# A change to a kernel

A Trainium2 kernel in raw Bass. Each change is traced through the code before it is run; then its result is given, and at the end why.

## The inputs

From the reference program:

~~~python
kernel_name = 'mk_seq_preln_d1_jaxref_r4_7a8758'
~~~

The reference program's inputs, by name, type and shape:

~~~text
L0_attn_x_bld: float32 [2, 2048, 256]
L0_attn_Wq: float32 [256, 16, 64]
L0_attn_Wkv_down: float32 [256, 64]
L0_attn_Wk_up: float32 [64, 16, 64]
L0_attn_Wv_up: float32 [64, 16, 64]
L0_attn_Wout: float32 [16, 64, 256]
L0_ffn_router_W: float32 [2, 256, 6]
L0_ffn_router_b: float32 [2, 6]
L0_ffn_gate_bias: float32 [2, 6]
L0_ffn_exp_Wup: float32 [6, 256, 256]
L0_ffn_exp_bup: float32 [6, 256]
L0_ffn_exp_Wg: float32 [6, 256, 256]
L0_ffn_exp_bg: float32 [6, 256]
L0_ffn_exp_Wdown: float32 [6, 256, 256]
L0_ffn_exp_bdown: float32 [6, 256]
L0_ffn_share_Wup: float32 [256, 512]
L0_ffn_share_bup: float32 [512]
L0_ffn_share_Wg: float32 [256, 256]
L0_ffn_share_bg: float32 [256]
L0_ffn_share_Wdown: float32 [256, 256]
L0_ffn_share_bdown: float32 [256]
L0_ffn_norm_w: float32 [2, 256]
~~~

## The kernel

This version passes the check below. Parts that the changes do not touch are left out, as marked.

~~~python
from contextlib import ExitStack
import numpy as np
import concourse.bass as bass
from concourse import mybir
F32 = mybir.dt.float32
F32R = mybir.dt.float32r
ALU = mybir.AluOpType
ACT = mybir.ActivationFunctionType
AX = mybir.AxisListType
P = 128
B, L, D = 2, 2048, 256
H, HD, LD = 16, 64, 64
E, I = 6, 256
NE = 8
ROUNDS = 2
DT = D // P
BLK = 512
TPB = BLK // P
QB = L // BLK
KT = L // P
PAIRS = H // 2
# ... lines 22 to 25 left out
DMA = 16
# ... lines 27 to 39 left out
    for n, after in zip(numbers, numbers[1:] + [None]):
# ... lines 41 to 82 left out
def build_attention(nc, T, w, y_dram, recip_rows, zero_rows, x_slots, m_kept, n_kept):
    with ExitStack() as ctx:
        def sb(name, shape, dt=F32):
            return ctx.enter_context(nc.sbuf_tensor(name, shape, dt))
        names = ["qk_in0", "qk_in1", "vo_in", "wd_in", "blank", "shapes", "zero_set", "zero_stored",
                 "m_made", "m_hi", "m_lo", "n_made", "n_hi", "n_lo", "wd_hi", "wd_lo",
                 "loaded0", "loaded1", "loaded2", "loaded3",
                 "stats", "mean", "var", "rstd",
                 "x_normed",
                 "turned",
                 "x_hi", "x_lo",
# ... lines 94 to 121 left out
        S = {n: ctx.enter_context(nc.semaphore("a_" + n)) for n in names}
# ... lines 123 to 126 left out
        both = sb("pr", [P, KT * D])
# ... lines 128 to 138 left out
        st, mv, rs, ve = (y[:, i, 0:KT * n].rearrange("p (t n) -> p t n", n=n)
                          for i, n in enumerate((6, 2, 1, 1)))
        st_next, mv_next = sb("st_next", [P, 2, 6]), sb("mv_next", [P, TPB, 2])
        with ExitStack() as first:
            wq, wo, wk, _, wv = (first.enter_context(nc.sbuf_tensor(n, [HD, H, d], F32))
                                 for n, d in (("wq", D), ("wo", D), ("wk", LD), ("apart", LD), ("wv", LD)))
        ph = sb("ph", [P, RING, BLK], F32R)
        pl = sb("pl", [P, RING, BLK], F32R)
        qa.append(sb("q_parts1", [P, L], F32R))
        qc.append(sb("q_row1", [LD + 1, L], F32R))
        wd = q_raw[:, 0:DT * LD].rearrange("p (t c) -> p t c", t=DT)
        zero = y[:, 2:4, BLK - ZERO // 2:BLK]
        x_v = [w["x"][b].rearrange("(t p) d -> p t d", p=P) for b in range(B)]
        ps, xh, xl, khs, kls, vas, vcs = (T[k] for k in ("ps", "xt_hi", "xt_lo", "k_hi", "k_lo", "v_hi", "v_lo"))
# ... lines 153 to 159 stand in the diff
            return START_JOBS.index(("proj", qb))
        def first_row_job(qb):
            return START_JOBS.index(("row", qb))
        def first_max_steps(g):
            steps = [m for m in range(STEPS) if MAX_STEPS[m][0] // TPB == g]
            return steps[:TPB], steps[TPB:]
        def jobs_at(s, p):
            return [(JOBS_BEFORE[p] + n, j) for n, j in enumerate(JOBS[p]) if j[0] == s]
        def jobs_to(p, *job):
            at = [n for n, j in enumerate(JOBS[p]) if j[1:] == job]
# ... lines 170 to 181 left out
        def block_jobs(job, s, after, p, first):
            for half in range(2):
                for qb in range(QB):
# ... lines 185 to 187 left out
                    elif at == s + 2 * STEPS and not first:
# ... lines 189 to 205 left out
        def make_lo(eng, p, s, first, sem):
# ... lines 207 to 211 left out
            eng.tensor_tensor(pl[:, s % RING, 0:w], pr[:, s % PR_RING, 0:w], f32(ph[:, s % RING, 0:w]),
                              ALU.subtract).then_inc(sem, 1)
        with nc.Block() as block:
            @block.sync
            def _(sp):
# ... lines 217 to 224 left out
                def keep(n):
                    pair, k = n // 2 % PAIRS, n % 2
                    if n < 2 * PAIRS:
                        src = f32(T[("m_hi", "m_lo")[k]][:, pair, :, :])
                        sp.dma_start(m_kept[k, pair].rearrange("p (t c) -> p t c", t=DT), src).then_inc(S["kept"], DMA)
                    else:
                        src = f32(T[("n_hi", "n_lo")[k]][:, pair, :])
# ... lines 232 to 258 left out
                def turn(p, more, first=False):
                    for half in range(2):
                        for qb in range(QB):
# ... lines 262 to 264 left out
                            elif not first:
# ... lines 266 to 278 left out
                            if (p, half, qb) == (PAIRS - 3, 1, 2):
                                load_next(1)
                            if (p, half, qb) == (PAIRS - 2, 0, 3):
                                load_next(2)
                            if (p, half, qb) == (PAIRS - 2, 1, 1):
                                load_next(3)
                def load_x(g):
                    sp.dma_start(x[:, TPB * g:TPB * (g + 1), :],
                                 x_v[0][:, TPB * g:TPB * (g + 1), :]).then_inc(S[f"loaded{g}"], DMA)
                def load_qk(n, hs):
# ... lines 289 to 300 stand in the diff
                sp.dma_start(zero_rows.rearrange("p (a n) -> p a n", a=2), zero).then_inc(S["zero_stored"], DMA)
                sp.wait_ge(S["zero_stored"], DMA)
                sp.wait_ge(S["m_lo"], 4)
                sp.wait_ge(S["n_lo"], 4)
                for p in range(TURNS):
                    turn(p, p < TURNS - 2, first=p == 0)
                store(TURNS - 1, 1, QB - 1)
                for qb in range(QB):
                    sp.wait_ge(S[f"stored{qb}"], DMA * 2 * TURNS)
# ... lines 310 to 312 left out
            def _(pe):
                def project(pair, qb, job):
                    if pair < PAIRS:
                        hi, lo = T["m_hi"][:, pair], T["m_lo"][:, pair]
                        pe.wait_ge(S["m_lo"], pair // 2 + 1)
# ... lines 318 to 322 left out
                    c = slice(BLK * qb, BLK * (qb + 1))
# ... lines 324 to 345 left out
                def scores(half, m, s, p, first, last):
# ... lines 347 to 354 left out
                    q = slice(BLK * qb + off, BLK * (qb + 1))
                    k = slice(kt * P, (kt + 1) * P)
# ... lines 357 to 379 left out
                def turn_next(g, dt, job):
                    if dt == 0:
                        pe.wait_ge(S["x_normed"], KT + TPB * (g + 1))
# ... lines 383 to 387 left out
                def latents_next(g, job):
                    pe.wait_ge(S["bank_read"], job)
                    c = slice(BLK * g, BLK * (g + 1))
# ... lines 391 to 401 left out
                def turn(p, first, last):
# ... lines 403 to 405 left out
                    for s in range(2 * STEPS):
# ... lines 407 to 410 left out
                        for job, (_, kind, head, qb) in jobs_at(s, p):
                            if kind == "row":
                                row(qb, 2 * p + head, job)
                            elif kind == "proj":
                                project(p + 1, qb, job)
                            elif kind == "turn":
                                turn_next(head, qb, job)
                            elif kind == "lat":
                                latents_next(head, job)
                            else:
                                values_next(head, job)
                        scores(half, m, s, p, first, last)
                        if s >= LAG:
# ... lines 424 to 454 stand in the diff
                    pe.wait_ge(S["x_normed"], TPB * (g + 1))
                    if g >= 2:
                        pe.wait_ge(S["x_lo"], DT * (g - 1))
                    for dt in range(DT):
                        for j in range(TPB):
                            mm = pe.transpose(ps[:, TURN_BANKS[g % 2][dt], j * P:(j + 1) * P],
                                              x[:, TPB * g + j, dt * P:(dt + 1) * P], T["ident"][:, :])
                    mm.then_inc(S["turned"], 1)
                def latents(g):
                    c = slice(BLK * g, BLK * (g + 1))
# ... lines 465 to 471 left out
                                       start=n == 0, stop=n == len(terms) - 1)
                    mm.then_inc(S["lat"], 1)
                def turn_latents(g):
                    pe.wait_ge(S["lat_copied"], g + 1)
                    for j in range(TPB):
                        t = TPB * g + j
                        mm = pe.transpose(ps[:, LAT_BANK, j * LD:(j + 1) * LD], lat[:, t * P:(t + 1) * P],
                                          T["ident"][0:LD, 0:LD])
                    mm.then_inc(S["lat_turned"], 1)
# ... lines 481 to 495 stand in the diff
                        row(g - 1, 0, first_row_job(g - 1))
                    early, late = first_max_steps(g)
                    for n, m in enumerate(early + late):
                        max_scores(0, m, g, m, 0, first=m < 2)
                        if n == 0 and g + 1 < QB:
                            start_project(g + 1)
                        if n == 1 and g + 1 < QB:
# ... lines 503 to 514 stand in the diff
                pe.wait_ge(S["k_lo"], QB)
                pe.wait_ge(S["n_lo"], 4)
                pe.wait_ge(S["filled"], 3)
                turns(pe, turn)
                for s in range(2 * STEPS - LAG, 2 * STEPS):
                    use_latents(TURNS - 1, s)
            @block.scalar
            def _(act):
                def read_queries(pair, qb, job, first=False):
                    act.wait_ge(S["bank_made"], job + 1)
# ... lines 525 to 537 left out
                def copy_queries(half, qb, read, scored):
# ... lines 539 to 542 left out
                    c = slice(BLK * qb, BLK * (qb + 1))
                    act.activation(qc[half][0:LD, c], q_raw[half * LD:(half + 1) * LD, c], ACT.Copy).then_inc(S["q_copy"], 1)
                def x_hi_next(g, dt, job):
                    act.wait_ge(S["bank_made"], job + 1)
                    act.activation(xh[:, dt, BLK * g:BLK * (g + 1)], ps[:, BANK, :], ACT.Copy).then_inc(S["x_hi"], 1)
                def latents_hi_next(g, job):
                    c = slice(BLK * g, BLK * (g + 1))
# ... lines 550 to 565 left out
                def turn(p, first, last):
                    for s in range(2 * STEPS):
# ... lines 568 to 581 left out
                        for job, (_, kind, head, jqb) in jobs_at(s, p):
                            if kind == "row":
                                read_row(2 * p + head, head % 2, jqb, job)
                            elif kind == "proj":
                                read_queries(p + 1, jqb, job)
                            elif kind == "turn":
                                x_hi_next(head, jqb, job)
                            elif kind == "lat":
# ... lines 590 to 594 left out
                def x_hi(g):
                    act.wait_ge(S["turned"], g + 1)
                    for dt in range(DT):
                        act.activation(xh[:, dt, BLK * g:BLK * (g + 1)], ps[:, TURN_BANKS[g % 2][dt], :],
                                       ACT.Copy).then_inc(S["x_hi"], 1)
                def latents_hi(g):
                    c = slice(BLK * g, BLK * (g + 1))
# ... lines 602 to 609 left out
                def m_hi(a):
                    act.wait_ge(S["m_made"], a + 1)
                    act.activation(T["m_hi"][:, 2 * a:2 * a + 2], ps[:, M_BANKS[a], :].rearrange("p (a t c) -> p a t c", a=2, t=DT),
                                   ACT.Copy, scale=SCALE).then_inc(S["m_hi"], 1)
                def n_hi(a):
                    act.wait_ge(S["n_made"], a + 1)
                    act.activation(T["n_hi"][:, 2 * a:2 * a + 2, :], ps[:, N_BANKS[a], :].rearrange("p (a c) -> p a c", c=D),
                                   ACT.Copy).then_inc(S["n_hi"], 1)
                def start_group(g):
                    if g == 0:
                        act.wait_ge(S["wd_lo"], 2)
                    read_queries(0, g, project_job(g), first=True)
                    latents_hi(g)
                    copy_queries(0, g, project_job(g) + 1, None)
# ... lines 624 to 636 stand in the diff
                    if g + 1 < QB:
# ... lines 638 to 650 stand in the diff
                    copy_queries(1, n - QB, project_job(n - QB) + 1, None)
                turns(act, turn)
                late_jobs(copy_sums, LAG + 1)
            @block.gpsimd
            def _(pool):
                def split_lo(half, qb, no, los=None):
                    if los is not None:
                        pool.wait_ge(S["lo_pool"], los)
                    c = slice(BLK * qb, BLK * (qb + 1))
                    hi, lo = slice(half * LD, (half + 1) * LD), slice((1 - half) * LD, (2 - half) * LD)
                    pool.wait_ge(S["q_hi"], no + 1)
                    pool.tensor_tensor(qa[half][lo, c], q_raw[hi, c], f32(qa[half][hi, c]),
                                       ALU.subtract).then_inc(S["q_lo"], 1)
                    pool.wait_ge(S["q_lo"], no + 1)
                def turn(p, first, last):
                    for s in range(2 * STEPS):
# ... lines 667 to 673 left out
                        if p == PAIRS - 1 and s == 0:
# ... lines 675 to 677 left out
                            fill(1)
                def rstd_next(g):
# ... lines 680 to 682 left out
                    pool.tensor_tensor(mv_next[:, :, 1:2], mv_next[:, :, 1:2], T["minus_half"][:, 0:TPB, None],
                                       ALU.pow).then_inc(S["rstd"], 1)
                def fill(seq):
                    pool.memset(f32(kls[seq][LD:LD + 1, :]), -1.0).then_inc(S["filled"], 1)
                    pool.wait_ge(S["filled"], 3 * seq + 1)
                    pool.memset(f32(vas[seq][:, :, LD:P]), 1.0).then_inc(S["filled"], 1)
                    pool.memset(f32(vcs[seq][:, :, LD:P]), 0.0).then_inc(S["filled"], 1)
                def rstd(g):
                    ts = slice(TPB * g, TPB * (g + 1))
                    pool.wait_ge(S["mean"], TPB * (g + 1))
                    pool.tensor_scalar(ve[:, ts, :], mv[:, ts, 1:2], LN_EPS, None, ALU.add).then_inc(S["var"], 1)
                    pool.wait_ge(S["var"], g + 1)
                    pool.tensor_tensor(rs[:, ts, :], ve[:, ts, :], T["minus_half"][:, 0:TPB, None],
                                       ALU.pow).then_inc(S["rstd"], 1)
                def keys_lo(g):
                    c = slice(BLK * g, BLK * (g + 1))
# ... lines 699 to 716 stand in the diff
                pool.wait_ge(S["blank"], 4)
                for mask, sign in ((T["mask_kq"], 1), (T["mask_qk"], -1)):
                    pool.affine_select(out=mask[:, :], in_=mask[:, :], compare_op=ALU.is_ge, fill=MASK,
# ... lines 720 to 735 stand in the diff
            @block.vector
            def _(dve):
                def split_hi(half, qb, read, scored):
                    dve.wait_ge(S["bank_read"], read)
                    if scored is not None:
                        dve.wait_ge(S["scored"], scored)
                    c = slice(BLK * qb, BLK * (qb + 1))
                    hi = slice(half * LD, (half + 1) * LD)
                    dve.tensor_copy(qa[half][hi, c], q_raw[hi, c]).then_inc(S["q_hi"], 1)
                def mask_scores(p, s):
# ... lines 746 to 751 left out
                def divide(p, half, qb):
                    dve.wait_ge(S["recip_in"], DMA * (8 * p + 4 * half + qb + 1))
                    dve.tensor_tensor(y[0:LD, qb, :], y[0:LD, qb, :], rec[:, qb, :], ALU.mult).then_inc(S["normed"], 1)
                def turn(p, first, last):
                    for s in range(2 * STEPS):
# ... lines 757 to 774 left out
                        for job, (_, kind, head, jqb) in jobs_at(s - 1, p) if s else jobs_at(2 * STEPS - 1, p - 1) if p else ():
                            if kind == "turn":
                                x_lo_next(head, jqb)
                            elif kind == "lat":
                                keys_lo_next(head)
                            elif kind == "value":
                                values_lo_next(head)
                def moments_next(g):
                    dve.wait_ge(S[f"loaded{g}"], 2 * DMA)
                    if g:
                        dve.wait_ge(S["x_normed"], KT + TPB * g)
# ... lines 786 to 793 left out
                def norm_next(g):
                    dve.wait_ge(S["rstd"], QB + g + 1)
                    for j in range(TPB):
                        row = x_next[:, TPB * (g % 2) + j, :]
                        dve.tensor_scalar(row, row, mv_next[:, j, 0:1], mv_next[:, j, 1:2],
                                          ALU.subtract, ALU.mult).then_inc(S["x_normed"], 1)
                def x_lo_next(g, dt):
                    dve.wait_ge(S["x_hi"], DT * (QB + g) + dt + 1)
                    o = (slice(None), dt, slice(BLK * g, BLK * (g + 1)))
                    dve.tensor_tensor(xl[o], ps[:, BANK, :], f32(xh[o]), ALU.subtract).then_inc(S["bank_read"], 1)
                def keys_lo_next(g):
                    dve.wait_ge(S["lat_copied"], QB + g + 1)
                    c = slice(BLK * g, BLK * (g + 1))
                    dve.tensor_tensor(kls[1][0:LD, c], ps[0:LD, BANK, :], f32(khs[1][0:LD, c]), ALU.subtract).then_inc(S["bank_read"], 1)
                def values_lo_next(g):
                    dve.wait_ge(S["v_hi"], QB + g + 1)
                    o = (slice(None), slice(TPB * g, TPB * (g + 1)), slice(0, LD))
                    dve.tensor_tensor(vcs[1][o], ps[:, BANK, 0:TPB * LD].rearrange("p (t c) -> p t c", c=LD),
                                      f32(vas[1][o]), ALU.subtract).then_inc(S["bank_read"], 1)
# ... lines 813 to 833 left out
                def moments(g):
                    ts = range(TPB * g, TPB * (g + 1))
                    dve.wait_ge(S[f"loaded{g}"], DMA)
                    for t in ts:
                        dve.bn_stats(st[:, t, :], x[:, t, :]).then_inc(S["stats"], 1)
                    for t in ts:
                        dve.wait_ge(S["stats"], t + 1)
                        dve.bn_aggr(mv[:, t, :], st[:, t, :]).then_inc(S["mean"], 1)
                def norm(g):
                    dve.wait_ge(S["rstd"], g + 1)
                    for t in range(TPB * g, TPB * (g + 1)):
                        dve.tensor_scalar(x[:, t, :], x[:, t, :], mv[:, t, 0:1], rs[:, t, :],
                                          ALU.subtract, ALU.mult).then_inc(S["x_normed"], 1)
                def x_lo(g):
                    for dt in range(DT):
                        dve.wait_ge(S["x_hi"], DT * g + dt + 1)
                        o = (slice(None), dt, slice(BLK * g, BLK * (g + 1)))
                        dve.tensor_tensor(xl[o], ps[:, TURN_BANKS[g % 2][dt], :], f32(xh[o]), ALU.subtract).then_inc(S["x_lo"], 1)
                def values_lo(g):
                    dve.wait_ge(S["v_hi"], g + 1)
                    o = (slice(None), slice(TPB * g, TPB * (g + 1)), slice(0, LD))
                    dve.tensor_tensor(vc[o], ps[:, LAT_BANK, 0:TPB * LD].rearrange("p (t c) -> p t c", c=LD),
                                      f32(va[o]), ALU.subtract).then_inc(S["v_lo"], 1)
                def m_lo(a):
                    dve.wait_ge(S["m_hi"], a + 1)
                    dve.scalar_tensor_tensor(out=T["m_lo"][:, 2 * a:2 * a + 2],
                                             in0=ps[:, M_BANKS[a], :].rearrange("p (a t c) -> p a t c", a=2, t=DT), scalar=SCALE,
                                             in1=f32(T["m_hi"][:, 2 * a:2 * a + 2]), op0=ALU.mult, op1=ALU.subtract).then_inc(S["m_lo"], 1)
                def n_lo(a):
                    dve.wait_ge(S["n_hi"], a + 1)
                    dve.tensor_tensor(T["n_lo"][:, 2 * a:2 * a + 2, :], ps[:, N_BANKS[a], :].rearrange("p (a c) -> p a c", c=D),
                                      f32(T["n_hi"][:, 2 * a:2 * a + 2, :]), ALU.subtract).then_inc(S["n_lo"], 1)
                moments(0)
                for half in range(2):
                    dve.wait_ge(S["wd_hi"], half + 1)
# ... lines 869 to 884 stand in the diff
                    made = first_row_job(g - 2) + 1 if g >= 2 else None
                    for m in early:
                        read_max(m, m, g, made)
                    if g + 1 < QB:
                        split_hi(0, g + 1, project_job(g + 1) + 1, None)
                    else:
# ... lines 891 to 898 stand in the diff
                    if g + 2 < QB:
# ... lines 900 to 908 stand in the diff
                late_jobs(divide, DIVIDE_AFTER)
        clear_semaphores(nc, S.values())
def shared_tensors(nc, ctx):
    def sb(name, shape, dt=F32):
        return ctx.enter_context(nc.sbuf_tensor(name, shape, dt))
    return {
        "ps": ctx.enter_context(nc.psum_tensor("ps", [P, 8, BLK], F32)),
        "ident": sb("ident", [P, P]), "minus_half": sb("minus_half", [P, TPB]),
        "nn": sb("nn", [P, 2, PAIRS, D], F32R),
    }
def attention_tensors(nc, ctx, nn):
    def sb(name, shape, dt=F32):
        return ctx.enter_context(nc.sbuf_tensor(name, shape, dt))
# ... lines 922 to 924 left out
    m_hi, m_lo = (k[:, :].rearrange("p (a t c) -> p a t c", a=PAIRS, t=DT) for k in (k_hi[1], k_lo[1]))
    n_hi, n_lo = (v[:, :, :].rearrange("p t c -> p (t c)").rearrange("p (a d) -> p a d", d=D) for v in v_next)
    return {
        "mask_kq": sb("mask_kq", [P, P]), "mask_qk": sb("mask_qk", [P, P]),
        "m_hi": m_hi, "m_lo": m_lo, "n_hi": n_hi, "n_lo": n_lo,
# ... lines 930 to 944 left out
def build_tokens(nc, W, F, w, x_v, out_v, y_v, x_slots, e_slots, acc_dram, x1_dram):
    with ExitStack() as ctx:
        names = ["small_in", "stage0", "stage1", "filled",
# ... lines 948 to 951 left out
                 "stats", "mean", "var", "rstd", "x_norm",
# ... lines 953 to 965 left out
        S = {n: ctx.enter_context(nc.semaphore("f_" + n)) for n in names}
        ps, ident = W["ps"], W["ident"]
# ... lines 968 to 974 left out
        xcur, yg, x1t, wk = F["xcur"], F["yg"], F["x1t"], F["wk"]
# ... lines 976 to 979 left out
        ss = wk[:, 0:4 * BLK].rearrange("p (k n) -> p k n", n=BLK)
        g0 = wk[:, 4 * BLK:6 * BLK].rearrange("p (m n) -> p m n", n=BLK)
        xg = wk[:, 0:4 * D].rearrange("p (k d) -> p k d", d=D)
        es = wk[:, 4 * D:6 * D].rearrange("p (k d) -> p k d", d=D)
        eg = wk[:, 6 * D:8 * D].rearrange("p (k d) -> p k d", d=D)
        eo = wk[:, 8 * D:12 * D].rearrange("p (k d) -> p k d", d=D)
# ... lines 986 to 988 left out
        full = slice(None)
# ... lines 990 to 1013 left out
        with nc.Block() as block:
            @block.sync
            def _(sp):
# ... lines 1017 to 1070 left out
                def load_acc(r):
                    if r == 0:
                        sp.wait_ge(S["acc_stored"], DMA * 8)
                    elif r == 8:
# ... lines 1075 to 1079 left out
                    elif r >= 10:
# ... lines 1081 to 1107 left out
                for n in small:
                    sp.dma_start(W[n][tuple(slice(None) for _ in W[n].shape)], w[n]).then_inc(S["small_in"], DMA)
# ... lines 1110 to 1180 left out
            def _(pe):
# ... lines 1182 to 1195 left out
                def turn(r, n):
                    if r == 8:
                        pe.wait_ge(S["t_out"], 2 * TILES)
                    elif n == 16:
                        pe.wait_ge(S["t_out"], 4 * TILES)
                    elif n == 17:
                        pe.wait_ge(S["t_glo"], 4 * TILES)
                    elif n:
# ... lines 1204 to 1227 left out
                def shared_up(r, ks):
                    for k in ks:
# ... lines 1230 to 1241 left out
                        elif r:
# ... lines 1243 to 1261 left out
                def shared_down(r):
                    if r == 8:
                        pe.wait_ge(S["t_glo"], 2 * TILES)
                    elif r == LATE[0]:
                        pe.wait_ge(S["xt_hi"], 2 * 17 + 2)
                        pe.wait_ge(S["xt_lo"], 2 * 17 + 2)
                    elif r == LATE[1]:
                        pe.wait_ge(S["xt_hi"], 2 * 16 + 2)
                        pe.wait_ge(S["xt_lo"], 2 * 16 + 2)
                    elif r:
# ... lines 1272 to 1362 left out
                def tile_up(t):
# ... lines 1364 to 1368 left out
                    tile_bias(out, t, slice(0, 2 * I))
# ... lines 1370 to 1374 left out
                def turn_gated(t):
# ... lines 1376 to 1378 left out
                    elif t < 2:
# ... lines 1380 to 1385 left out
                def tile_down(t):
# ... lines 1387 to 1396 left out
                    tile_bias(out, t, slice(2 * I, 2 * I + D))
# ... lines 1398 to 1438 left out
            def _(act):
# ... lines 1440 to 1445 left out
                def xt_hi(r):
# ... lines 1447 to 1449 left out
                    elif r < 15:
# ... lines 1451 to 1609 left out
            def _(pool):
                def y_lo_odd(r, pair):
                    pool.wait_ge(S["y_hi"], PAIRS * r + pair + 1)
                    pool.tensor_tensor(y_lo[:, pair % 4, :], y_raw[:, pair % 4, :], f32(y_hi[:, pair % 4, :]),
                                       ALU.subtract).then_inc(S["y_lo_odd"], 1)
                def rstd(r):
                    pool.wait_ge(S["var"], r + 1)
                    pool.tensor_tensor(F["rs"][:, :], F["var"][:, :], W["minus_half"][:, :], ALU.pow).then_inc(S["rstd"], 1)
                def g_lo(r):
                    for m in range(2):
                        pool.wait_ge(S["g_hi"], 2 * r + m + 1)
                        pool.tensor_tensor(gg[:, 1, m, :], g0[:, m, :], f32(gg[:, 0, m, :]), ALU.subtract).then_inc(S["g_lo"], 1)
# ... lines 1622 to 1644 left out
                def block_of(r):
                    if 10 <= r < 14:
                        rms(r - 6)
                    if r + 1 < 8:
                        rstd(r + 1)
# ... lines 1650 to 1693 left out
                pool.affine_select(out=W["earlier"][:, :, :, :], in_=W["earlier"][:, :, :, :], compare_op=ALU.is_gt, fill=0.0,
                                   base=0, pattern=[[0, TPB], [1, E], [-1, E]], channel_multiplier=0).then_inc(S["filled"], 1)
                pool.affine_select(out=W["before"][:, :], in_=W["before"][:, :], compare_op=ALU.is_gt, fill=0.0,
# ... lines 1697 to 1699 left out
                rstd(0)
# ... lines 1701 to 1719 left out
            def _(dve):
                def y_lo_even(r, pair):
                    dve.wait_ge(S["y_hi"], PAIRS * r + pair + 1)
                    dve.tensor_tensor(y_lo[:, pair % 4, :], y_raw[:, pair % 4, :], f32(y_hi[:, pair % 4, :]),
                                      ALU.subtract).then_inc(S["y_lo_even"], 1)
                def residual(r):
                    dve.wait_ge(S[f"x_in{r % 2}"], DMA * (r // 2 + 1))
                    for k in range(2):
                        dve.wait_ge(S["proj"], PAIRS * r + PAIRS)
                        two = x1t[:, r % 2, 2 * k:2 * k + 2, :]
                        dve.tensor_tensor(two, ps[:, k, :].rearrange("p (j d) -> p j d", d=D), two, ALU.add).then_inc(S["x1"], 1)
                def moments(r):
                    for j in range(TPB):
                        dve.wait_ge(S["x1"], 2 * r + j // 2 + 1)
                        dve.bn_stats(F["st"][:, j, :], x1t[:, r % 2, j, :]).then_inc(S["stats"], 1)
                    for j in range(TPB):
                        dve.wait_ge(S["stats"], TPB * r + j + 1)
                        dve.bn_aggr(F["mv"][:, j, :], F["st"][:, j, :]).then_inc(S["mean"], 1)
                    dve.wait_ge(S["mean"], TPB * (r + 1))
                    dve.tensor_scalar(F["var"][:, :, None], F["mv"][:, :, 1:2], LN_EPS, None, ALU.add).then_inc(S["var"], 1)
                def layernorm(r):
                    b, q = part(r)
                    dve.wait_ge(S["rstd"], r + 1)
# ... lines 1743 to 1746 left out
                    for j in range(TPB):
                        dve.tensor_scalar(xcur[:, b, q, j, :], x1t[:, r % 2, j, :], F["mv"][:, j, 0:1], F["rs"][:, j:j + 1],
                                          ALU.subtract, ALU.mult).then_inc(S["x_norm"], 1)
                def xt_lo(r):
                    out, bank = (xt_late, DOWN_BANK) if r == 17 else (xt, T_BANK)
                    for dt in range(DT):
                        dve.wait_ge(S["xt_hi"], 2 * r + dt + 1)
                        dve.tensor_tensor(out[:, 1, dt, :], ps[:, bank + dt, :], f32(out[:, 0, dt, :]), ALU.subtract).then_inc(S["xt_lo"], 1)
                def choose(r):
# ... lines 1756 to 1761 left out
                    js = slice(TPB * q, TPB * (q + 1))
# ... lines 1763 to 1772 left out
                    dve.tensor_tensor(eq[:, :, :, :], eq[:, :, :, :], W["earlier"][:, :, :, :], ALU.mult).then_inc(S["route"], 1)
# ... lines 1774 to 1782 left out
                    dve.tensor_tensor(bi[:, :, :], first, second, ALU.subtract).then_inc(S["route"], 1)
                    dve.wait_ge(S["route"], base + 10)
                    dve.tensor_tensor(bi[:, :, :], bi[:, :, :], gt[:, :, :], ALU.mult).then_inc(S["route"], 1)
                    dve.wait_ge(S["route"], base + 11)
                    dve.tensor_reduce(F["diff"][:, :], bi[:, :, :], AX.X, ALU.add).then_inc(S["diff"], 1)
                def weigh(r):
                    b, q = part(r)
                    js = slice(TPB * q, TPB * (q + 1))
                    dve.wait_ge(S["tanh"], r + 1)
                    dve.tensor_scalar(F["mix"][:, b, 0, js], F["tanh"][:, :], 0.5, 0.5, ALU.mult, ALU.add).then_inc(S["route"], 1)
                    dve.tensor_scalar(F["mix"][:, b, 1, js], F["tanh"][:, :], -0.5, 0.5, ALU.mult, ALU.add).then_inc(S["route"], 1)
# ... lines 1794 to 1807 left out
                def first_tiles(g):
                    large, ntile = F["large"], F["ntile"]
                    assigned(g, 6, dve.tensor_scalar(W["steps"][:, 0:JT], W["count"][:, 0:JT], float(P), None, ALU.mult))
# ... lines 1811 to 1813 left out
                    assigned(g, 9, dve.tensor_tensor(F["lower"][:, :, :], W["earlier"][:, 0, :, :],
                                                     ntile[:, None, :].broadcast_to([P, E, E]), ALU.mult))
                    assigned(g, 10, dve.tensor_reduce(F["base_t"][:, :], F["lower"][:, :, :], AX.X, ALU.add))
                def places(g):
                    place = F["place"]
                    local, total = (F["ranks"][:, a, :].rearrange("p (j e) -> p j e", e=E) for a in range(2))
                    assigned(g, 11, dve.tensor_tensor(place[:, :, :], F["run0"][:, 8:24, :], total, ALU.subtract))
                    assigned(g, 12, dve.tensor_tensor(place[:, :, :], place[:, :, :], local, ALU.add))
                    assigned(g, 13, dve.tensor_scalar(F["base_s"][:, :], F["base_t"][:, :], float(P), None, ALU.mult))
                    assigned(g, 14, dve.tensor_tensor(place[:, :, :], place[:, :, :],
                                                      F["base_s"][:, None, :].broadcast_to([P, JT, E]), ALU.add))
                def slots(g):
                    b = g % 2
                    for k, mask in enumerate((F["first"], F["second"])):
                        assigned(g, 15 + 2 * k, dve.tensor_tensor(F["picked"][:, :, :], F["place"][:, :, :], mask[:, b], ALU.mult))
# ... lines 1829 to 1839 left out
                def gated(r, k):
# ... lines 1841 to 1848 left out
                    dve.scalar_tensor_tensor(out=out, in0=ps[:, 2 * (k % 2), :], scalar=W["share_b_up2"][:, k:k + 1], in1=ss[:, k, :],
                                             op0=ALU.add, op1=ALU.mult).then_inc(S["gated"], 1)
# ... lines 1851 to 1853 left out
                def take_shared(r):
# ... lines 1855 to 1857 left out
                    elif r:
                        dve.wait_ge(S["acc_stored"], DMA * r)
                    for k in range(2):
                        dve.wait_ge(S["down"], 2 * r + k + 1)
                        js = slice(2 * k, 2 * k + 2)
                        if r in LATE:
                            two = acc_rows(r)[:, js, :]
                            dve.tensor_tensor(two, ps[:, down_bank(r) + k, :].rearrange("p (j d) -> p j d", d=D), two, ALU.add).then_inc(S["acc"], 1)
# ... lines 1866 to 1868 left out
                def split_shared():
                    up, down = stage_parts(1)
                    dve.wait_ge(S["w_hi"], 1)
                    dve.tensor_tensor(sup[:, 1, 0].rearrange("p n t i -> p (n t i)"), up.rearrange("p n t i -> p (n t i)"),
                                      f32(sup[:, 0, 0].rearrange("p n t i -> p (n t i)")), ALU.subtract).then_inc(S["w_lo"], 1)
                    for n in range(2):
                        dve.wait_ge(S["w_hi"], 2 + n)
                        dve.tensor_tensor(sup[:, 1, 1, n], ps[:, 2 + n, :].rearrange("p (t d) -> p t d", t=2),
                                          f32(sup[:, 0, 1, n]), ALU.subtract).then_inc(S["w_lo"], 1)
                    dve.wait_ge(S["w_hi"], 4)
                    dve.tensor_tensor(sdn[:, 1], down, f32(sdn[:, 0]), ALU.subtract).then_inc(S["w_lo"], 1)
# ... lines 1880 to 1884 left out
                    dve.scalar_tensor_tensor(out=W["exp_biases"][:, 2 * I:2 * I + D], in0=W["share_b_down"][:, :], scalar=2.0,
                                             in1=W["exp_biases"][:, 2 * I:2 * I + D], op0=ALU.mult, op1=ALU.add).then_inc(S["bias_sum"], 1)
                def split_experts(r):
                    for k in range(2):
# ... lines 1889 to 1891 left out
                        dve.tensor_tensor(wu[:, 1, e, :, 0:I], up, f32(wu[:, 0, e, :, 0:I]), ALU.subtract).then_inc(S["w_lo"], 1)
                        dve.wait_ge(S["w_hi"], SPLIT[f"gate{e}"])
                        dve.tensor_tensor(wu[:, 1, e, :, I:2 * I], ps[:, 2 + k, :].rearrange("p (t d) -> p t d", t=2),
                                          f32(wu[:, 0, e, :, I:2 * I]), ALU.subtract).then_inc(S["w_lo"], 1)
# ... lines 1896 to 1899 left out
                def split_down(es):
                    for e in es:
                        dve.wait_ge(S["w_hi"], SPLIT[f"down{e}"])
                        dve.tensor_tensor(down_lo[:, e], down_raw[:, e % 4], f32(down_hi[:, e]), ALU.subtract).then_inc(S["w_lo"], 1)
                def bias_lo():
                    dve.wait_ge(S["bias_hi"], 1)
                    dve.tensor_tensor(W["bias"][32:32 + E, :], W["exp_biases"][:, :], f32(W["bias"][0:E, :]), ALU.subtract).then_inc(S["bias_lo"], 1)
                def add_first(u):
# ... lines 1908 to 1912 left out
                    elif r >= 12 and u % TPB == 0:
                        dve.wait_ge(S[f"acc_kept{r % 2}"], DMA)
                    elif u % TPB == 0:
# ... lines 1916 to 1921 left out
                    dve.scalar_tensor_tensor(out=row, in0=got, scalar=F["mix"][:, g % 2, 0, j:j + 1], in1=row,
                                             op0=ALU.mult, op1=ALU.add).then_inc(S["add_a"], 1)
                def add_second(u):
# ... lines 1925 to 1928 left out
                    dve.scalar_tensor_tensor(out=row, in0=got, scalar=F["mix"][:, g % 2, 1, j:j + 1], in1=row,
                                             op0=ALU.mult, op1=ALU.add).then_inc(S["add_b"], 1)
                def variance(r):
# ... lines 1932 to 1934 left out
                    dve.tensor_scalar(F["rms_var"][:, r % 2, :], F["sums"][:, r % 2, :], 1.0 / D, RMS_EPS, ALU.mult, ALU.add).then_inc(S["scale_var"], 1)
                def normalize(r):
# ... lines 1937 to 1939 left out
                    for j in range(TPB):
                        row = acc_rows(r)[:, j, :]
                        out = row if c else xcur[:, b, q, j, :]
                        dve.scalar_tensor_tensor(out=out, in0=row, scalar=F["rms"][:, r % 2, j:j + 1], in1=W["norm_w"][:, c, :],
                                                 op0=ALU.mult, op1=ALU.mult).then_inc(S["scaled"], 1)
# ... lines 1945 to 1953 left out
                def block_of(r):
# ... lines 1955 to 2002 left out
                    if r + 2 < 8:
                        moments(r + 2)
                def tile_lo(t):
                    dve.wait_ge(S["t_hi"], t + 1)
                    dve.tensor_tensor(tx[:, t % 2, 1].rearrange("p t n -> p (t n)"), ps[:, TX + t % 2, 0:D],
                                      f32(tx[:, t % 2, 0].rearrange("p t n -> p (t n)")), ALU.subtract).then_inc(S["t_lo"], 1)
                def tile_gated(t):
# ... lines 2010 to 2012 left out
                    dve.tensor_tensor(eg[:, t % 2, :], ps[:, TU + t % 2, 0:I], es[:, t % 2, :], ALU.mult).then_inc(S["t_g"], 1)
                def tile_glo(t):
                    dve.wait_ge(S["t_ghi"], t + 1)
                    dve.tensor_tensor(tg[:, t % 2, 1].rearrange("p t n -> p (t n)"), ps[:, TG + t % 2, 0:D],
                                      f32(tg[:, t % 2, 0].rearrange("p t n -> p (t n)")), ALU.subtract).then_inc(S["t_glo"], 1)
# ... lines 2018 to 2056 left out
                dve.tensor_tensor(F["own_parts"][:, :], F["own_parts"][:, :], W["count"][:, 0:E], ALU.mult).then_inc(S["own_bias"], 1)
# ... lines 2058 to 2060 left out
                moments(0)
                layernorm(0)
                dve.wait_ge(S["router_hi"], 1)
                dve.tensor_tensor(W["router"][:, 1], F["router_raw"][:, :, :, :], f32(W["router"][:, 0]),
                                  ALU.subtract).then_inc(S["router_lo"], 1)
# ... lines 2066 to 2072 left out
                moments(1)
# ... lines 2074 to 2080 left out
                def late_lo(r):
                    for m in range(2):
                        dve.wait_ge(S["g_hi"], 2 * r + m + 1)
                        dve.tensor_tensor(gg[:, 1, m, :], g0[:, m, :], f32(gg[:, 0, m, :]), ALU.subtract).then_inc(S["g_lo"], 1)
# ... lines 2085 to 2134 left out
def build_mixture(nc, W, w, y_dram, x_slots, out):
# ... lines 2136 to 2138 left out
    with ExitStack() as ctx:
        def sb(name, shape, dt=F32):
            return ctx.enter_context(nc.sbuf_tensor(name, shape, dt))
# ... lines 2142 to 2152 left out
        W["earlier"] = sb("earlier", [P, TPB, E, E])
        W["before"], W["all"] = sb("before", [P, P]), sb("all", [P, P])
        W["count"], W["steps"], W["own"] = sb("count", [P, TILES]), sb("steps", [P, JT]), sb("own", [P, 1])
        F = {"yy": sb("yy", [P, 2, 4, BLK], F32R), "xt": sb("xt", [P, 2, DT, BLK], F32R), "gg": sb("gg", [P, 2, 2, BLK], F32R),
             "pick": sb("pick", [P, 2, TILES], F32R),
             "xcur": sb("xcur", [P, 2, QB, TPB, D]), "yg": sb("yg", [P, 4 * BLK]), "x1t": sb("x1t", [P, 2, TPB, D]),
             "wk": sb("work", [P, 6 * BLK]), "accw": sb("accw", [P, TPB, D]), "accr": sb("accr", [P, 2, TPB, D]),
             "junk": sb("junk", [P, D]), "router_raw": sb("router_raw", [P, ROUNDS, DT, E]),
             "st": sb("st", [P, TPB, 6]), "mv": sb("mv", [P, TPB, 2]), "var": sb("var", [P, TPB]), "rs": sb("rs", [P, TPB]),
# ... lines 2162 to 2226 left out
~~~

## The check

Each version is built for the chip and then run in the instruction-level simulator with its race detector on. The run must end, and the outputs must be finite and agree with the reference within bounds. A version can fail by a data race, a semaphore race, a deadlock, NaN or inf, wrong values, a read of memory that it has not written, or a refusal by the build. The simulator fills memory that was never written with NaN and refuses most reads of bytes that still belong to an earlier tile.

## Change 1, to the kernel above

~~~diff
--- before.py
+++ after.py
@@ -153,7 +153,7 @@
         kh, kl, va, vc = khs[0], kls[0], vas[0], vcs[0]
         SCORE_BANK, MAX_BANK, Y_BANK, BANK = 0, 3, 5, 7
         TURN_BANKS = [(0, 1), (2, 5)]
-        M_BANKS, N_BANKS = (3, 4, 3, 0), (1, 2, 5, 0)
+        M_BANKS, N_BANKS = (3, 0, 1, 2), (5, 0, 1, 2)
         LAT_BANK = 6
         START_JOBS = [("proj", 0), ("proj", 1), ("row", 0), ("proj", 2), ("row", 1), ("proj", 3), ("row", 2)]
         def project_job(qb):
@@ -289,12 +289,12 @@
                     sp.dma_start(wq[:, hs, :], w["wqT"].rearrange("h k d -> k h d")[:, hs, :]).then_inc(S[f"qk_in{n}"], DMA)
                     sp.dma_start(wk[:, hs, :], w["wkT"].rearrange("h k c -> k h c")[:, hs, :]).then_inc(S[f"qk_in{n}"], DMA)
                 load_x(0)
-                load_qk(0, slice(0, 4))
                 sp.dma_start(wd, w["wdown"].rearrange("(t p) c -> p t c", p=P)).then_inc(S["wd_in"], DMA)
                 load_x(1)
-                load_qk(1, slice(4, H))
+                load_qk(0, slice(0, 4))
                 load_x(2)
                 load_x(3)
+                load_qk(1, slice(4, H))
                 sp.dma_start(wv[:, :, :], w["wvT"].rearrange("h k c -> k h c")).then_inc(S["vo_in"], DMA)
                 sp.dma_start(wo[:, :, :], w["wout"].rearrange("h k d -> k h d")).then_inc(S["vo_in"], DMA)
                 sp.wait_ge(S["zero_set"], 1)
@@ -424,31 +424,33 @@
                             use_latents(p, s - LAG)
                         elif not first:
                             use_latents(p - 1, 2 * STEPS + s - LAG)
-                def make_m(a):
-                    pe.wait_ge(S["qk_in1" if a else "qk_in0"], 2 * DMA)
-                    if a == 2:
-                        pe.wait_ge(S["m_lo"], 1)
-                    if a == 3:
+                def make_m(h):
+                    a = h // 4
+                    if h == 0:
+                        pe.wait_ge(S["qk_in0"], 2 * DMA)
+                    elif h == 4:
+                        pe.wait_ge(S["qk_in1"], 2 * DMA)
                         pe.wait_ge(S["x_lo"], DT * 3)
-                    for h in range(4 * a, 4 * a + 4):
-                        for dt in range(DT):
-                            col = (h // 2 % 2 * DT + dt) * P + h % 2 * LD
-                            mm = pe.matmul(ps[:, M_BANKS[a], col:col + LD], wq[:, h, dt * P:(dt + 1) * P], wk[:, h, :],
-                                           start=True, stop=True)
-                    mm.then_inc(S["m_made"], 1)
-                def make_n(a):
-                    if a == 0:
+                    elif h == 12:
+                        pe.wait_ge(S["x_lo"], DT * 4)
+                    for dt in range(DT):
+                        col = (h // 2 % 2 * DT + dt) * P + h % 2 * LD
+                        mm = pe.matmul(ps[:, M_BANKS[a], col:col + LD], wq[:, h, dt * P:(dt + 1) * P], wk[:, h, :],
+                                       start=True, stop=True)
+                    if h % 4 == 3:
+                        mm.then_inc(S["m_made"], 1)
+                def make_n(h):
+                    a = h // 4
+                    if h == 0:
                         pe.wait_ge(S["vo_in"], 2 * DMA)
-                        pe.wait_ge(S["x_lo"], DT * 3)
-                    elif a < 3:
                         pe.wait_ge(S["x_lo"], DT * 4)
-                    else:
-                        pe.wait_ge(S["m_lo"], 4)
-                    for h in range(4 * a, 4 * a + 4):
-                        half, two = h % 2, h // 2 % 2
-                        mm = pe.matmul(ps[half * LD:(half + 1) * LD, N_BANKS[a], two * D:(two + 1) * D],
-                                       wv[:, h, :], wo[:, h, :], start=True, stop=True)
-                    mm.then_inc(S["n_made"], 1)
+                    elif h % 4 == 0:
+                        pe.wait_ge(S["m_lo"], a + 1)
+                    half, two = h % 2, h // 2 % 2
+                    mm = pe.matmul(ps[half * LD:(half + 1) * LD, N_BANKS[a], two * D:(two + 1) * D],
+                                   wv[:, h, :], wo[:, h, :], start=True, stop=True)
+                    if h % 4 == 3:
+                        mm.then_inc(S["n_made"], 1)
                 def turn_x(g):
                     if g == 0:
                         pe.wait_ge(S["shapes"], 1)
@@ -481,15 +483,13 @@
                 def start_project(g):
                     pe.wait_ge(S["x_lo"], DT * (g + 1))
                     project(0, g, project_job(g))
-                make_m(0)
                 turn_x(0)
+                for h in range(4):
+                    make_m(h)
                 turn_x(1)
                 start_project(0)
                 latents(0)
-                make_m(1)
                 turn_latents(0)
-                make_m(2)
-                pe.wait_ge(S["m_lo"], 3)
                 pe.wait_ge(S["shapes"], 3)
                 for g in range(QB):
                     if g:
@@ -503,12 +503,12 @@
                             latents(g + 1)
                         if n == 2 and g + 2 < QB:
                             turn_x(g + 2)
-                        if (g, n) == (2, 2):
-                            make_m(3)
-                        if (g, n) == (2, 6):
-                            make_n(0)
-                        if g == 3 and n in (2, 6, 10):
-                            make_n(n // 4 + 1)
+                        if g == 1 and n % 2:
+                            make_m(4 + n // 2)
+                        if g == 2 and n % 3 < 2:
+                            make_m(8 + n // 3 * 2 + n % 3)
+                        if g == 3:
+                            make_n(n)
                         if n == 3 and g + 1 < QB:
                             turn_latents(g + 1)
                 pe.wait_ge(S["v_lo"], QB)
@@ -624,13 +624,11 @@
                 act.wait_ge(S["wd_in"], DMA)
                 for half in range(2):
                     act.activation(T["wd_hi"][:, :, half * LD:(half + 1) * LD], wd, ACT.Copy).then_inc(S["wd_hi"], 1)
+                x_hi(0)
                 m_hi(0)
-                x_hi(0)
                 x_hi(1)
                 start_group(0)
-                m_hi(1)
                 values_hi(0)
-                m_hi(2)
                 for g in range(QB):
                     if g:
                         read_row(0, 0, g - 1, first_row_job(g - 1))
@@ -638,13 +636,14 @@
                         start_group(g + 1)
                     if g + 2 < QB:
                         x_hi(g + 2)
-                    if g == 2:
-                        m_hi(3)
                     if g + 1 < QB:
                         values_hi(g + 1)
+                    if g == 1:
+                        m_hi(1)
                     if g == 2:
-                        n_hi(0)
-                for a in range(1, 4):
+                        m_hi(2)
+                        m_hi(3)
+                for a in range(4):
                     n_hi(a)
                 act.wait_ge(S["zero_stored"], DMA)
                 for n in range(QB, FIRST_SPLITS):
@@ -699,18 +698,13 @@
                     pool.wait_ge(S["lat_copied"], g + 1)
                     pool.tensor_tensor(kl[0:LD, c], lat[:, c], f32(kh[0:LD, c]), ALU.subtract).then_inc(S["k_lo"], 1)
                     pool.wait_ge(S["k_lo"], g + 1)
-                def norm(g):
-                    pool.wait_ge(S["rstd"], g + 1)
-                    pool.wait_ge(S["x_normed"], TPB * g)
-                    for t in range(TPB * g, TPB * (g + 1)):
-                        pool.tensor_scalar(x[:, t, :], x[:, t, :], mv[:, t, 0:1], rs[:, t, :],
-                                           ALU.subtract, ALU.mult).then_inc(S["x_normed"], 1)
-                    pool.wait_ge(S["x_normed"], TPB * (g + 1))
                 pool.memset(T["minus_half"][:, :], -0.5).then_inc(S["blank"], 1)
                 pool.memset(T["ident"][:, :], 0.0).then_inc(S["blank"], 1)
                 pool.wait_ge(S["blank"], 2)
                 pool.affine_select(out=T["ident"][:, :], in_=T["ident"][:, :], compare_op=ALU.not_equal, fill=1.0,
                                    base=0, pattern=[[-1, P]], channel_multiplier=1).then_inc(S["shapes"], 1)
+                pool.wait_ge(S["shapes"], 1)
+                fill(0)
                 pool.memset(T["mask_kq"][:, :], 0.0).then_inc(S["blank"], 1)
                 pool.memset(T["mask_qk"][:, :], 0.0).then_inc(S["blank"], 1)
                 pool.memset(zero, 0.0).then_inc(S["zero_set"], 1)
@@ -720,16 +714,13 @@
                                        base=0, pattern=[[sign, P]], channel_multiplier=-sign).then_inc(S["shapes"], 1)
                 rstd(0)
                 rstd(1)
-                pool.wait_ge(S["rstd"], 2)
-                fill(0)
                 rstd(2)
-                norm(2)
                 for g in range(QB):
+                    pool.wait_ge(S["rstd"], QB if g else QB - 1)
                     split_lo(0, g, g)
                     keys_lo(g)
                     if g == 0:
                         rstd(QB - 1)
-                        norm(QB - 1)
                 for n in range(QB, FIRST_SPLITS):
                     split_lo(1, n - QB, n)
                 turns(pool, turn)
@@ -869,16 +860,16 @@
                     dve.tensor_tensor(T["wd_lo"][:, :, half * LD:(half + 1) * LD], wd,
                                       f32(T["wd_hi"][:, :, half * LD:(half + 1) * LD]), ALU.subtract).then_inc(S["wd_lo"], 1)
                 norm(0)
+                moments(1)
+                x_lo(0)
+                norm(1)
                 m_lo(0)
-                moments(1)
-                norm(1)
-                x_lo(0)
                 moments(2)
                 x_lo(1)
+                norm(2)
                 split_hi(0, 0, project_job(0) + 1, None)
-                m_lo(1)
+                moments(QB - 1)
                 values_lo(0)
-                m_lo(2)
                 dve.wait_ge(S["shapes"], 3)
                 for g in range(QB):
                     early, late = first_max_steps(g)
@@ -891,8 +882,11 @@
                         for n in range(QB, FIRST_SPLITS):
                             split_hi(1, n - QB, project_job(n - QB) + 1, None)
                     if g == 0:
-                        moments(QB - 1)
+                        norm(QB - 1)
                     if g == 2:
+                        m_lo(1)
+                    if g == 3:
+                        m_lo(2)
                         m_lo(3)
                     for m in late:
                         read_max(m, m, g, made)
@@ -900,9 +894,7 @@
                         x_lo(g + 2)
                     if g + 1 < QB:
                         values_lo(g + 1)
-                    if g == 2:
-                        n_lo(0)
-                for a in range(1, 4):
+                for a in range(4):
                     n_lo(a)
                 turns(dve, turn)
                 late_jobs(invert, INVERT_AFTER)
~~~

### Trace

1. Hunks in order.
- Banks: `M_BANKS` becomes (3,0,1,2), `N_BANKS` (5,0,1,2).
- sync: `load_qk(0)` moves behind `load_x(1)`, `load_qk(1)` behind `load_x(3)`.
- PE: `make_m` and `make_n` become per-head with new waits on `x_lo`, `m_lo`, `qk_in*`; `wait m_lo>=3` goes; heads are spread through the max steps of g=1,2,3.
- ACT: `x_hi(0)` goes before `m_hi(0)`; `m_hi(1..3)` move to the ends of g=1 and g=2; all `n_hi` come after the loop.
- Pool: `norm` is removed, `fill(0)` is early, a `rstd` wait is added in the loop.
- DVE: takes `norm(2)`, `norm(3)`; `m_lo`, `n_lo`, `moments(3)` move.

2. Does each group supply the right head count? `first_max_steps(g)` takes the steps whose query tile lies in group g. The definition of `MAX_STEPS` is left out. With causal blocks a tile of group g meets g+1 key blocks, so 4(g+1) steps: 4, 8, 12, 16. At g=1, odd n=1,3,5,7 gives heads 4,5,6,7. At g=2, n=0,1,3,4,6,7,9,10 gives 8 to 15. At g=3, n=0..15 gives `make_n(0..15)`. Each head is made once, and `h % 4 == 3` gives four increments each of `m_made` and `n_made`. The three new formulas agree with 8, 12 and 16 exactly.

3. Bank 3: `make_m(0..3)` writes it, then `max_scores` reuses it, and `wait m_lo>=3` is gone. What orders them? `start_project(0)` calls `project(0, ...)`, which has `pe.wait_ge(S["m_lo"], pair // 2 + 1)`, that is 1, before any max step. `m_lo(0)` itself waits for `m_hi` 1, so both readers are finished. `m_lo(1..3)` no longer involve banks 3 or 4.

4. Bank 0 for heads 4 to 7. The earlier users are `turn_x(0)` and `turn_x(2)`, banks (0,1). Head 4 waits `x_lo >= 6`, reached when `x_lo(2)` has read both banks; each of those waited for the matching `x_hi`. That covers bank 1 for heads 8 to 11 as well, since PE issues them later. Bank 2 for heads 12 to 15 was used by `turn_x(3)`, banks (2,5); `x_lo >= 8` stands at h=12. `turn_x(3)` at g=1, n=2 writes 2 and 5 only, so it misses bank 0 while that fills.

5. `make_n`. Bank 5 at h=0 waits `x_lo >= 8`. h=4 reuses bank 0 after `m_lo >= 2`, h=8 bank 1 after 3, h=12 bank 2 after 4. These match the banks of m_lo(1), (2), (3). The turns reuse all of them after `pe.wait_ge(S["n_lo"], 4)`. Every product is a single `start=True` matmul; the Trainium skill's PSUM page says that such a start clears bits, not data, so neighbouring columns survive.

6. Weights: head 0 waits `qk_in0` 32, head 4 waits `qk_in1` 32, head 0 of N waits `vo_in` 32. All later heads follow on PE. The sync reorder changes issue only; each semaphore still counts its own pair of loads.

7. Could the start be circular? DVE: moments(0), wd_lo, norm(0) (`rstd` 1), moments(1), x_lo(0), norm(1), m_lo(0). PE: turn_x(0) at `x_normed` 4, heads 0-3, turn_x(1) at 8. ACT: x_hi(0), m_hi(0), x_hi(1). x_lo(0) needs only turn_x(0). norm(1) needs Pool's rstd(1), which needs `mean` 8 from moments(1). m_lo(0) needs m_hi(0). All are satisfied earlier in their queues. Then moments(2), x_lo(1), norm(2): rstd(2) needs `mean` 12 from moments(2). split_hi(0,0) follows start_project(0).

8. g=0: DVE's `norm(QB - 1)` waits `rstd` 4. Pool reaches rstd(3) after split_lo(0,0) and keys_lo(0), needing `q_hi` 1 and `lat_copied` 1, both already issued; `mean` 16 comes from moments(3) before the loop. Pool's new waits are 3 at g=0 and 4 at g=1, after rstd(2) and rstd(3). DVE then runs x_lo(2), which PE's turn_x(2) at n=2 (`x_normed` 12) feeds.

9. g=1: ACT's m_hi(1) waits for `m_made` 2, PE at n=7. PE needs DVE's reads of earlier maxima, and DVE's m_lo(1) sits only in g=2, so those reads are not held back. g=2: DVE meets m_lo(1) after four early reads; m_hi(1) is already feasible. ACT's m_hi(2) and m_hi(3) wait for n=4 and n=10; PE gets to n=10 on DVE's late reads. Those need projections already copied out. h=12 needs m_lo(3). No loop closes.

10. Overlaid SBUF: `ph`, `pl`, `qa[1]`, `qc[1]` reuse the freed space of wq, wo, wk, apart, wv. `RING` is left out, so offsets cannot be formed. Is `wk` overwritten by `split_hi(1, ...)` now that m_lo(2), m_lo(3) come after it? Before it, DVE has run `read_max` for g=3, n=0..3. Those need PE results issued after head 15 (g=2, n=10), and the TensorE page has matmuls completing in program order, so all wq and wk reads are over. wo and wv reads go on to n=15; `copy_queries(1, ...)` follows n_hi(3) on ACT, hence `n_made` 4. `split_hi(1, ...)` beside the N products needs `qa[1]` clear of wo and wv; in the old order make_n(2), make_n(3) also came after those splits' enabling reads, so this overlap is not newly opened.

11. Removed Pool `norm`: `x_normed` now has DVE alone as its writer in this phase, 4, 8, 12, 16 in order. norm(2) and norm(3) read `rs` behind `rstd`, and `mv` behind the `mean` that Pool waited for. x is loaded, as moments(g) waited on DVE itself.

12. Early `fill(0)` writes the spare row of kls[0] and columns LD:P of vas[0], vcs[0]; keys_lo, values_hi and values_lo write the other parts. PE still waits `filled` 3. `blank` still reaches 4 before the masks are used. `m_lo` and `n_lo` keep one PSUM input each.

13. No fault follows from the printed lines. The riskiest new access is the max-score write to bank 3 without the old `m_lo` wait; `project`'s wait on `m_lo` closes it. The next is the overlay of `wk`, closed by the early `read_max`. The left-out allocation and step tables leave some doubt. The forecast is a pass.

Verdict before the run: it passes the check (chance of passing: 84 in 100).

### Result

The version passed the check. It also gave the right result on a Trainium2 chip.

## Why change 1 passed

A near version failed with a data race:

~~~text
RaceCondition: Serialization hazard (Pool instruction with Q7 core 4 writing SBUF partitions 64-79 then Pool instruction with Q7 core 0 writing SBUF partitions 64-79): the earlier instruction is Pool instruction #8 and engine Pool is only synchronized with Pool instructions through #6 when the current instruction issues; two Q7 cores both reading, or both writing, the same 16 SBUF partitions at the same time can corrupt data and hang the Pool engine (seen on trn2 hardware). Make the Pool engine wait for the earlier instruction's completion before it issues the current one.
Earlier instruction:
[cut]
~~~

From that version to this one:

~~~diff
--- before.py
+++ after.py
@@ -704,4 +704,5 @@
                 pool.affine_select(out=T["ident"][:, :], in_=T["ident"][:, :], compare_op=ALU.not_equal, fill=1.0,
                                    base=0, pattern=[[-1, P]], channel_multiplier=1).then_inc(S["shapes"], 1)
+                pool.wait_ge(S["shapes"], 1)
                 fill(0)
                 pool.memset(T["mask_kq"][:, :], 0.0).then_inc(S["blank"], 1)
~~~

The easiest place to break is the early `fill(0)`. It now follows the `affine_select` that writes all of `T["ident"]`. Its first memset writes `kls[seq][LD:LD + 1, :]`, which starts at partition 64.

The Q7 cores are counted from the operand's start. The ident write therefore gives partitions 64-79 to core 4, and the memset gives them to core 0. The GPSIMD page of the Trainium skill says consecutive Pool instructions are no barrier between cores. `pool.wait_ge(S["shapes"], 1)` orders the two, because the `affine_select` carries that increment.

The near version lacks only this line. Its message gives core 4 then core 0 on partitions 64-79, with Pool synchronized through #6 and the earlier instruction being #8. The pair is likely this `affine_select` and this memset: `wait_ge(S["blank"], 2)` covers only the memsets before it. The rule that both writes on the same 16 partitions are a hazard comes from the message.

The kernel before the change was protected by `pool.wait_ge(S["rstd"], 2)` ahead of `fill(0)`. Inside `fill`, the wait on `filled` orders the next start change. In the loop, `pool.wait_ge(S["rstd"], QB if g else QB - 1)` stands between `rstd` and `split_lo`, whose output for half 0 starts at 64; its removal was not run.

The trace in hindsight. The forecast was right. Steps 10 and 13 are false in one point: `split_hi(1, ...)` writes partitions 64-127 of `qa[1]`, while `wq`, `wo`, `wk` and `wv` are allocated as `[HD, H, d]` and lie on partitions 0-63, so that write cannot reach them. The write to check against the weights was Pool's `split_lo(1, ...)`, which writes partitions 0-63 of `qa[1]`, and the trace does not name it. The trace still missed the most delicate point. Step 1 does not list `pool.wait_ge(S["shapes"], 1)`. Step 12 checks `fill(0)` only for separate bytes and counts, not for which Q7 core serves partitions 64-79. Step 8 reads the `rstd` waits only for deadlock. Step 13 names bank 3 as the riskiest access. Steps 2 to 9 support the rest: 4, 8, 12 and 16 steps per group fit the head formulas, and the bank and semaphore counts recount correctly. Steps 2 and 10 rested on left-out lines, `MAX_STEPS` and `RING`. The passing run fits both and shows no race in the SBUF overlay on the simulated schedule.

To carry over. When a Pool instruction moves next to another whose operand starts at a different partition, work out which Q7 core serves each 16 partitions from each start, and look for a wait on the earlier one's completion even where the tensors differ.
